# A change to a kernel

A Trainium2 kernel in Tile for eight cores. Each change is traced through the code before it is run; then its result is given, and at the end why.

## The inputs

From the reference program:

~~~python
kernel_name = 'mk_decoder_preln_d1_seqx_r4_36b8fe'
~~~

The reference program's inputs, by name, type and shape, before any split over the cores:

~~~text
x: bfloat16 [32, 256, 256]
ctx_768: bfloat16 [32, 77, 192]
L0_attn_Wq: bfloat16 [64, 256]
L0_attn_Wk: bfloat16 [64, 256]
L0_attn_Wphi: bfloat16 [64]
L0_attn_Wy_w: bfloat16 [256, 256]
L0_attn_Wy_b: bfloat16 [256]
L0_attn_We_w: bfloat16 [256, 64]
L0_attn_We_b: bfloat16 [256]
L0_xattn_Wq: bfloat16 [256, 256]
L0_xattn_bq: bfloat16 [256]
L0_xattn_Wk: bfloat16 [192, 256]
L0_xattn_bk: bfloat16 [256]
L0_xattn_Wv: bfloat16 [192, 256]
L0_xattn_bv: bfloat16 [256]
L0_xattn_Wo: bfloat16 [256, 256]
L0_xattn_bo: bfloat16 [256]
L0_ffn_Wr: bfloat16 [256, 8]
L0_ffn_br: bfloat16 [8]
L0_ffn_W1: bfloat16 [8, 256, 512]
L0_ffn_b1: bfloat16 [8, 512]
L0_ffn_W2: bfloat16 [8, 512, 256]
L0_ffn_b2: bfloat16 [8, 256]
~~~

## The kernel

This version passes the check below.

~~~python
import numpy as np
import ml_dtypes
import concourse.tile as tile
from concourse import mybir
BF = mybir.dt.bfloat16
F32 = mybir.dt.float32
ALU = mybir.AluOpType
AF = mybir.ActivationFunctionType
AX = mybir.AxisListType
CORES = ("core_a", "core_b", "hbm")
NB = 4
C = 256
A = 64
NK = 77
CH = 16
NPOOL = 8
def input_shard_spec():
    return {"x": (CORES, None, None), "ctx_768": (CORES, None, None)}
def _np_consts():
    ident = np.eye(128, dtype=np.float32)
    gm = np.zeros((128, 128), np.float32)
    for g in range(2):
        gm[g * 64:(g + 1) * 64, g::2] = 1.0
    hm = np.zeros((128, 8), np.float32)
    for h in range(8):
        hm[h * 16:(h + 1) * 16, h] = 1.0
    negE = np.zeros((16, 16, NK), np.float32)
    for h in range(16):
        negE[h, h, :] = -1.0
    selE = np.zeros((8, 8, 128), np.float32)
    for e in range(8):
        selE[e, e, :] = 1.0
    iota8 = np.tile(np.arange(8, dtype=np.float32), (128, 1))
    return ident, gm, hm, negE, selE, iota8
def kernel(tc, ins, outs):
    nc = tc.nc
    out = outs[0]
    V, S, G, T, SY = nc.vector, nc.scalar, nc.gpsimd, nc.tensor, nc.sync
    ident_n, gm_n, hm_n, negE_n, selE_n, iota_n = _np_consts()
    b16 = ml_dtypes.bfloat16
    def inl(name, arr, dt=b16):
        return nc.inline_tensor(np.ascontiguousarray(arr.astype(dt)), name=name)
    from contextlib import ExitStack
    with ExitStack() as st:
        E = st.enter_context
        cp = E(tc.sbuf_pool(name="const", bufs=1))
        wk = E(tc.sbuf_pool(name="work", bufs=2))
        zp = E(tc.sbuf_pool(name="zp", bufs=3))
        ep = E(tc.sbuf_pool(name="ep", bufs=4))
        etp = E(tc.sbuf_pool(name="etp", bufs=5))
        w3 = E(tc.sbuf_pool(name="w3", bufs=3))
        hp = E(tc.sbuf_pool(name="hp", bufs=1))
        p_tr = E(tc.psum_pool(name="p_tr", bufs=2))
        p_s = E(tc.psum_pool(name="p_s", bufs=1))
        p_a = E(tc.psum_pool(name="p_a", bufs=1))
        p_b = E(tc.psum_pool(name="p_b", bufs=1))
        p_y = E(tc.psum_pool(name="p_y", bufs=1))
        p_big = E(tc.psum_pool(name="p_big", bufs=2))
        def small(shape, dt, name, pool=None):
            return (pool or p_a).tile(shape, dt, name=name, tag="m")
        def cload(name, arr, shape, dt=BF, ndt=b16, eng=None):
            t = cp.tile(list(shape), dt, name=name)
            d = inl(name + "_d", arr, ndt)
            (eng or SY).dma_start(out=t[:], in_=d[:])
            return t
        ident = cload("ident", ident_n, (128, 128))
        identf = cload("identf", ident_n, (128, 128), F32, np.float32)
        xb = []
        for b in range(NB):
            t = cp.tile([128, 2, C], BF, name=f"xb{b}")
            SY.dma_start(out=t[:], in_=ins["x"][b].rearrange("(t p) c -> p t c", p=128))
            xb.append(t)
        wqk = cp.tile([128, C], BF, name="wqk")
        SY.dma_start(out=wqk[0:64, :], in_=ins["L0_attn_Wq"][:, :])
        SY.dma_start(out=wqk[64:128, :], in_=ins["L0_attn_Wk"][:, :])
        wy = cp.tile([128, 2, C], BF, name="wy")
        SY.dma_start(out=wy[:], in_=ins["L0_attn_Wy_w"][:, :].rearrange("(t p) c -> p t c", p=128))
        we = cp.tile([128, 2, 2, A], BF, name="we")
        for g in range(2):
            SY.dma_start(out=we[:, :, g, :], in_=ins["L0_attn_We_w"][:, :].rearrange("(t p) a -> p t a", p=128))
        wsel = cp.tile([128, 32], BF, name="wsel")
        V.memset(wsel[:], 0.0)
        SY.dma_start(out=wsel[0:64, 0:1], in_=ins["L0_attn_Wphi"][:].rearrange("(a o) -> a o", o=1))
        SY.dma_start(out=wsel[64:128, 1:2], in_=ins["L0_attn_Wphi"][:].rearrange("(a o) -> a o", o=1))
        yb = cp.tile([2, C], BF, name="yb")
        SY.dma_start(out=yb[0:1, :], in_=ins["L0_attn_Wy_b"][:].rearrange("(o c) -> o c", o=1))
        SY.dma_start(out=yb[1:2, :], in_=ins["L0_attn_We_b"][:].rearrange("(o c) -> o c", o=1))
        gm = cload("gm", gm_n, (128, 128))
        hm = cload("hm", hm_n, (128, 8))
        negE = cload("negE", negE_n, (16, 16, NK))
        selE = cload("selE", selE_n, (8, 8, 128))
        iota8 = cload("iota8", iota_n, (128, 8), F32, np.float32)
        xwq = cp.tile([128, 2, C], BF, name="xwq")
        SY.dma_start(out=xwq[:], in_=ins["L0_xattn_Wq"][:, :].rearrange("(t p) c -> p t c", p=128))
        xwk = cp.tile([96, 2, C], BF, name="xwk")
        SY.dma_start(out=xwk[:], in_=ins["L0_xattn_Wk"][:, :].rearrange("(t p) c -> p t c", p=96))
        xwv = cp.tile([96, 2, C], BF, name="xwv")
        SY.dma_start(out=xwv[:], in_=ins["L0_xattn_Wv"][:, :].rearrange("(t p) c -> p t c", p=96))
        xwo = cp.tile([128, 2, C], BF, name="xwo")
        SY.dma_start(out=xwo[:], in_=ins["L0_xattn_Wo"][:, :].rearrange("(t p) c -> p t c", p=128))
        cols = cp.tile([128, 3, 2], BF, name="cols")
        for k, nm in enumerate(("L0_xattn_bq", "L0_xattn_bk", "L0_xattn_bv")):
            for t_ in range(2):
                SY.dma_start(out=cols[:, k, t_:t_ + 1], in_=ins[nm][t_ * 128:(t_ + 1) * 128].rearrange("(p o) -> p o", o=1))
        bo = cp.tile([1, C], BF, name="bo")
        SY.dma_start(out=bo[:], in_=ins["L0_xattn_bo"][:].rearrange("(o c) -> o c", o=1))
        ctx = cp.tile([NK, NB, 192], BF, name="ctx")
        SY.dma_start(out=ctx[:], in_=ins["ctx_768"][:, :, :].rearrange("b k d -> k b d"))
        wr = cp.tile([128, 2, 8], BF, name="wr")
        SY.dma_start(out=wr[:], in_=ins["L0_ffn_Wr"][:, :].rearrange("(t p) e -> p t e", p=128))
        brr = cp.tile([1, 8], BF, name="brr")
        SY.dma_start(out=brr[:], in_=ins["L0_ffn_br"][:].rearrange("(o c) -> o c", o=1))
        b2 = cp.tile([8, C], BF, name="b2")
        SY.dma_start(out=b2[:], in_=ins["L0_ffn_b2"][:, :])
        w1 = cp.tile([128, 8, 2, 512], BF, name="w1")
        w2 = cp.tile([128, 8, 4, C], BF, name="w2")
        ones_row = cp.tile([2, 128], BF, name="ones_row")
        V.memset(ones_row[:], 1.0)
        cneg = cp.tile([128, 128], BF, name="cneg")
        V.memset(cneg[:], -0.5e-4)
        epsq = cp.tile([128, 1], F32, name="epsq")
        V.memset(epsq[:], 1e-8)
        epsln = cp.tile([128, 2], F32, name="epsln")
        V.memset(epsln[:], 1e-5)
        mhalf = cp.tile([128, 2], F32, name="mhalf")
        V.memset(mhalf[:], -0.5)
        mone = cp.tile([128, 1], F32, name="mone")
        V.memset(mone[:], -1.0)
        wqT = cp.tile([128, 2, 2, A], BF, name="wqT")
        wkT = cp.tile([128, 2, 2, A], BF, name="wkT")
        for cc in range(2):
            ps = small([128, 128], BF, "ps_w")
            T.transpose(ps[:], wqk[:, cc * 128:(cc + 1) * 128], ident[:])
            for g in range(2):
                V.tensor_copy(wqT[:, cc, g, :], ps[:, 0:64])
                V.tensor_copy(wkT[:, cc, g, :], ps[:, 64:128])
        wyT = cp.tile([128, 2, C], BF, name="wyT")
        for dt_ in range(2):
            for cc in range(2):
                ps = small([128, 128], BF, "ps_w")
                T.transpose(ps[:], wy[:, dt_, cc * 128:(cc + 1) * 128], ident[:])
                V.tensor_copy(wyT[:, cc, dt_ * 128:(dt_ + 1) * 128], ps[:])
        weT = cp.tile([128, C], BF, name="weT")
        for ct in range(2):
            ps = small([128, 128], BF, "ps_w")
            T.transpose(ps[:], we[:, ct].rearrange("p g a -> p (g a)"), ident[:])
            V.tensor_copy(weT[:, ct * 128:(ct + 1) * 128], ps[:])
        ball = cp.tile([128, C], F32, name="ball")
        ps = small([128, C], F32, "ps_w")
        T.matmul(ps[:], lhsT=cneg[:], rhs=weT[:], start=True, stop=False)
        T.matmul(ps[:], lhsT=ones_row[0:2, 0:128], rhs=yb[:], start=False, stop=True)
        V.tensor_copy(ball[:], ps[:])
        colsf = cp.tile([128, 3, 2], F32, name="colsf")
        V.tensor_copy(colsf[:], cols[:])
        bqs = cp.tile([128, 2], F32, name="bqs")
        V.tensor_scalar(out=bqs[:], in0=cols[:, 0, :], scalar1=0.25, scalar2=None, op0=ALU.mult)
        bo2 = cp.tile([1, C], BF, name="bo2")
        ps = small([1, C], F32, "ps_w")
        for cc in range(2):
            T.matmul(ps[:], lhsT=cols[:, 2, cc:cc + 1], rhs=xwo[:, cc, :], start=(cc == 0), stop=False)
        T.matmul(ps[:], lhsT=ones_row[0:1, 0:1], rhs=bo[:], start=False, stop=True)
        V.tensor_copy(bo2[:], ps[:])
        def layernorm(src, dst, nm):
            st_ = wk.tile([128, 6], F32, name=f"st{nm}", tag="ln_st")
            mv = wk.tile([128, 2], F32, name=f"mv{nm}", tag="ln_mv")
            rs = wk.tile([128, 1], F32, name=f"rs{nm}", tag="ln_rs")
            mr = wk.tile([128, 1], F32, name=f"mr{nm}", tag="ln_mr")
            V.bn_stats(out=st_[:], in_=src)
            V.bn_aggr(out=mv[:], in_=st_[:])
            G.tensor_tensor(out=rs[:], in0=mv[:, 1:2], in1=epsln[:, 0:1], op=ALU.add)
            G.tensor_tensor(out=rs[:], in0=rs[:], in1=mhalf[:, 0:1], op=ALU.pow)
            G.tensor_tensor(out=mr[:], in0=mv[:, 0:1], in1=rs[:], op=ALU.mult)
            G.tensor_tensor(out=mr[:], in0=mr[:], in1=mone[:], op=ALU.mult)
            G.tensor_scalar(out=dst, in0=src, scalar1=rs[:, 0:1], scalar2=mr[:, 0:1], op0=ALU.mult, op1=ALU.add)
        def transp(src, pool=None):
            ps = small([128, 2, 128], BF, "ps_t", pool)
            for cc in range(2):
                T.transpose(ps[:, cc, :], src[:, cc * 128:(cc + 1) * 128], ident[:])
            return ps
        kbd = {}
        vaug = {}
        qkv = {}
        x1s = {}
        sTs = {}
        eTs = {}
        every = [nc.dram_tensor(f"every{n}", [8, 128, C], BF) for n in range(2 * NB)]
        def stage_w(e):
            SY.dma_start(out=w1[:, e], in_=ins["L0_ffn_W1"][e].rearrange("(t p) f -> p t f", p=128))
            SY.dma_start(out=w2[:, e], in_=ins["L0_ffn_W2"][e].rearrange("(t p) c -> p t c", p=128))
            r = wk.tile([128, 512], BF, name="w1row", tag="w1row")
            SY.dma_start(out=r[:], in_=ins["L0_ffn_W1"][e, 255:256, :].to_broadcast([128, 512]))
            yield
            yield
            V.tensor_tensor(out=w1[:, e], in0=w1[:, e], in1=r[:, None, :].to_broadcast([128, 2, 512]), op=ALU.subtract)
            SY.dma_start(out=w1[127:128, e, 1, :], in_=ins["L0_ffn_b1"][e:e + 1, :])
            yield
        def stage_kv(b):
            ps = small([96, 2, NK + 1], BF, "ps_c", p_y)
            for t_ in range(2):
                T.transpose(ps[:, t_, 0:NK], ctx[:, b, t_ * 96:(t_ + 1) * 96], ident[0:NK, 0:NK])
            yield
            cT = wk.tile([96, 2, NK], BF, name="cT")
            V.tensor_copy(cT[:], ps[:, :, 0:NK])
            kT = wk.tile([128, 2, NK], BF, name="kT")
            ps_ = small([128, 2 * NK + C], F32, "ps_k", p_y)
            ps = ps_[:, 0:2 * NK].rearrange("p (h k) -> p h k", k=NK)
            for hh in range(2):
                for t_ in range(2):
                    T.matmul(ps[:, hh, :], lhsT=xwk[:, t_, hh * 128:(hh + 1) * 128], rhs=cT[:, t_, :], start=(t_ == 0), stop=(t_ == 1))
            psv = ps_[0:NK, 2 * NK:2 * NK + C]
            for t_ in range(2):
                T.matmul(psv, lhsT=cT[:, t_, :], rhs=xwv[:, t_, :], start=(t_ == 0), stop=(t_ == 1))
            yield
            for hh in range(2):
                V.tensor_scalar(out=kT[:, hh, :], in0=ps[:, hh, :], scalar1=colsf[:, 1, hh:hh + 1], scalar2=None, op0=ALU.add)
            va = wk.tile([NK, 16, 17], BF, name="va")
            V.memset(va[:, :, 16:17], 1.0)
            V.tensor_copy(va[:, :, 0:16], psv.rearrange("k (h d) -> k h d", d=16))
            vaug[b] = va
            yield
            kb = wk.tile([128, 2, 8, NK], BF, name="kbd")
            for hh in range(2):
                G.tensor_tensor(out=kb[:, hh], in0=kT[:, hh, None, :].to_broadcast([128, 8, NK]),
                                in1=hm[:, :, None].to_broadcast([128, 8, NK]), op=ALU.mult)
                yield
            kbd[b] = kb
        def stage_a(b):
            xT = wk.tile([128, 2, 2, 128], BF, name="xT1")
            xns = []
            for t_ in range(2):
                xn = wk.tile([128, C], BF, name="xn1")
                layernorm(xb[b][:, t_, :], xn[:], "1")
                xns.append(xn)
            yield
            yield
            for t_ in range(2):
                ps = transp(xns[t_], p_y)
                yield
                V.tensor_copy(xT[:, :, t_, :], ps[:])
            xf = xT[:].rearrange("p c t n -> p c (t n)")
            psqk = small([128, 2, C], F32, "ps_q", p_y)
            psq, psk = psqk[:, 0, :], psqk[:, 1, :]
            for cc in range(2):
                T.matmul(psq, lhsT=wqT[:, cc].rearrange("p g a -> p (g a)"), rhs=xf[:, cc, :], start=(cc == 0), stop=(cc == 1))
            for cc in range(2):
                T.matmul(psk, lhsT=wkT[:, cc].rearrange("p g a -> p (g a)"), rhs=xf[:, cc, :], start=(cc == 0), stop=(cc == 1))
            yield
            qf = wk.tile([128, 128], F32, name="qf")
            kk = wk.tile([128, C], BF, name="kk")
            V.tensor_copy(kk[:], psk)
            for g in range(2):
                V.tensor_copy(qf[g * 64:(g + 1) * 64, :], psq[g * 64:(g + 1) * 64, :].rearrange("p (i g) -> p i g", g=2)[:, :, g])
            vy = w3.tile([128, 2, C], BF, name="vy")
            qkv[b] = (qf, kk, vy)
            ps = small([128, 2, C], F32, "ps_vy", p_y)
            for jt in range(2):
                for cc in range(2):
                    T.matmul(ps[:, jt, :], lhsT=xf[:, cc, jt * 128:(jt + 1) * 128], rhs=wyT[:, cc, :], start=(cc == 0), stop=(cc == 1))
            yield
            V.tensor_tensor(out=vy[:], in0=ps[:], in1=ball[:, None, :].to_broadcast([128, 2, C]), op=ALU.add)
        NU = 2 * NB
        NCK = 64 // CH
        zs, es = {}, {}
        def make_z(c):
            n, ck = divmod(c, NCK)
            b, u = divmod(n, 2)
            qf, kk, _ = qkv[b]
            p0 = u * 64 + ck * CH
            z = zp.tile([128, CH, C], BF, name="z")
            zs[c] = z
            nd = (CH - NPOOL) // 4
            for st_ in range(4):
                if st_ * 4 < NPOOL:
                    h = st_ * 4
                    G.tensor_tensor(out=z[:, h:h + 4, :], in0=kk[:, None, :].to_broadcast([128, 4, C]),
                                    in1=qf[:, p0 + h:p0 + h + 4, None].to_broadcast([128, 4, C]), op=ALU.add)
                for h in range(NPOOL + st_ * nd, NPOOL + (st_ + 1) * nd):
                    V.tensor_scalar(out=z[:, h, :], in0=kk[:], scalar1=qf[:, p0 + h:p0 + h + 1], scalar2=0.0, op0=ALU.add, op1=ALU.max)
                if st_ == 3:
                    V.tensor_scalar(out=z[:, 0:NPOOL, :], in0=z[:, 0:NPOOL, :], scalar1=0.0, scalar2=None, op0=ALU.max)
                yield
        def sqrt(c):
            z = zs.pop(c)
            e = ep.tile([128, CH, 2, 128], BF, name="e")
            es[c] = e
            S.activation(e[:].rearrange("p a b c -> p (a b c)"), z[:].rearrange("p a b -> p (a b)"), AF.Sqrt, bias=epsq[:, 0:1])
        def el_pe(n, k):
            if k == 0:
                sTs[n] = p_s.tile([128, 2, 160], F32, name="sT")
                eTs[n] = []
            ck, g4 = divmod(k, CH // 4)
            if g4 == 0:
                eTs[n].append(etp.tile([128, CH, 2, 128], BF, name="eT"))
            e, eT, sT = es[n * NCK + ck], eTs[n][ck], sTs[n]
            tr = p_tr.tile([128, 4, 2, 128], BF, name="tr")
            for kk_ in range(4):
                h = g4 * 4 + kk_
                pl = ck * CH + h
                for jh in range(2):
                    T.transpose(tr[:, kk_, jh, :], e[:, h, jh, :], ident[:])
                    T.matmul(sT[:, jh, 2 * pl:2 * pl + 32], lhsT=e[:, h, jh, :], rhs=wsel[:], start=True, stop=True)
            def evac(on_act=False):
                dst = eT[:, g4 * 4:g4 * 4 + 4].rearrange("p a b c -> p (a b c)")
                src = tr[:].rearrange("p a b c -> p (a b c)")
                V.tensor_copy(dst, src)
            return evac
        def stage_sm(n):
            b, u = divmod(n, 2)
            sS = wk.tile([128, 2, 128], F32, name="sS")
            V.tensor_copy(sS[:], sTs[n][:, :, 0:128])
            sI = small([128, 2, 128], F32, "sI")
            for jh in range(2):
                T.transpose(sI[:, jh, :], sS[:, jh, :], identf[:])
            yield
            nm = wk.tile([128, 1], F32, name="nm")
            V.tensor_reduce(out=nm[:], in_=sI[:].rearrange("p a b -> p (a b)"), axis=AX.X, op=ALU.max, negate=True)
            ex = wk.tile([128, 2, 128], BF, name="ex")
            den = wk.tile([128, 1], F32, name="den")
            S.activation(ex[:].rearrange("p a b -> p (a b)"), sI[:].rearrange("p a b -> p (a b)"), AF.Exp, bias=nm[:, 0:1], accum_out=den[:])
            yield "exp"
            rden = wk.tile([128, 1], F32, name="rden")
            V.tensor_scalar(out=rden[:], in0=den[:], scalar1=1e-9, scalar2=None, op0=ALU.add)
            V.reciprocal(out=rden[:], in_=rden[:])
            xTp = small([128, 2, 128], BF, "xTp")
            for jh in range(2):
                T.transpose(xTp[:, jh, :], ex[:, jh, :], ident[:])
            yield
            exT = wk.tile([128, 2, 160], BF, name="exT")
            V.memset(exT[:, :, 128:160], 0.0)
            V.tensor_copy(exT[:, :, 0:128], xTp[:])
            pe = small([128, 160], F32, "pe")
            for pl in range(64):
                for jh in range(2):
                    T.matmul(pe[:, 2 * pl:2 * pl + 32], lhsT=eTs[n][pl // CH][:, pl % CH, jh, :], rhs=exT[:, jh, 2 * pl:2 * pl + 32], start=(jh == 0), stop=(jh == 1))
                if pl % 16 == 15:
                    yield
            vy = qkv[b][2]
            E2 = wk.tile([128, 128], BF, name="E2")
            V.tensor_tensor(out=E2[:], in0=pe[:, 0:128], in1=gm[:], op=ALU.mult)
            ps = small([128, C], F32, "ps_o")
            for jh in range(2):
                T.matmul(ps[:], lhsT=exT[:, jh, 0:128], rhs=vy[:, jh, :], start=(jh == 0), stop=False)
            T.matmul(ps[:], lhsT=E2[:], rhs=weT[:], start=False, stop=True)
            yield
            x1 = w3.tile([128, C], F32, name="x1")
            V.scalar_tensor_tensor(out=x1[:], in0=ps[:], scalar=rden[:, 0:1], in1=xb[b][:, u, :], op0=ALU.mult, op1=ALU.add)
            x1s[n] = x1
            xn = wk.tile([128, C], BF, name="xn2")
            layernorm(x1[:], xn[:], "2")
            yield
            yield
            pt = transp(xn)
            yield
            xT = wk.tile([128, 2, 128], BF, name="xT2")
            V.tensor_copy(xT[:], pt[:])
            ps = small([128, 2, 128], F32, "ps_xq")
            for hh in range(2):
                for cc in range(2):
                    T.matmul(ps[:, hh, :], lhsT=xwq[:, cc, hh * 128:(hh + 1) * 128], rhs=xT[:, cc, :], start=(cc == 0), stop=(cc == 1))
            yield
            qT = wk.tile([128, 2, 128], BF, name="qT")
            for hh in range(2):
                V.tensor_scalar(out=qT[:, hh, :], in0=ps[:, hh, :], scalar1=0.25, scalar2=bqs[:, hh:hh + 1], op0=ALU.mult, op1=ALU.add)
            mq = wk.tile([128, 16], BF, name="mq")
            for hh in range(2):
                pss = []
                for h4 in range(2):
                    ps = p_big.tile([128, 4, NK], F32, name="ps_sm", tag="big")
                    T.matmul(ps[:], lhsT=qT[:, hh, :], rhs=kbd[b][:, hh, h4 * 4:h4 * 4 + 4, :], start=True, stop=True)
                    pss.append(ps)
                yield
                for h4 in range(2):
                    V.tensor_reduce(out=mq[:, hh * 8 + h4 * 4:hh * 8 + h4 * 4 + 4], in_=pss[h4][:], axis=AX.X, op=ALU.max)
            ps = small([16, 128], BF, "ps_mt")
            T.transpose(ps[:], mq[:], ident[:])
            yield
            mT = wk.tile([16, 128], BF, name="mT")
            V.tensor_copy(mT[:], ps[:])
            yield "exp"
            PT = hp.tile([NK, 16, 128], BF, name="PT")
            for h4 in range(4):
                ps = p_big.tile([NK, 4, 128], F32, name="ps_sT", tag="big")
                for k in range(4):
                    h = h4 * 4 + k
                    T.matmul(ps[:, k, :], lhsT=kbd[b][:, h // 8, h % 8, :], rhs=qT[:, h // 8, :], start=True, stop=False)
                    T.matmul(ps[:, k, :], lhsT=negE[:, h, :], rhs=mT[:], start=False, stop=True)
                S.activation(PT[:, h4 * 4:h4 * 4 + 4, :], ps[:], AF.Exp)
                yield
            yield "done"
            ps = p_big.tile([128, 16, 17], F32, name="ps_av", tag="big")
            for h in range(16):
                T.matmul(ps[:, h, :], lhsT=PT[:, h, :], rhs=vaug[b][:, h, :], start=True, stop=True)
            yield
            rd = wk.tile([128, 16], F32, name="rd")
            V.reciprocal(out=rd[:], in_=ps[:, :, 16])
            at = wk.tile([128, C], BF, name="at")
            V.tensor_tensor(out=at[:].rearrange("p (h d) -> p h d", d=16), in0=ps[:, :, 0:16],
                            in1=rd[:, :, None].to_broadcast([128, 16, 16]), op=ALU.mult)
            pt = transp(at, p_b)
            yield
            aT = wk.tile([128, 2, 128], BF, name="aT")
            V.tensor_copy(aT[:], pt[:])
            ps = small([128, C], F32, "ps_wo", p_b)
            for cc in range(2):
                T.matmul(ps[:], lhsT=aT[:, cc, :], rhs=xwo[:, cc, :], start=(cc == 0), stop=False)
            T.matmul(ps[:], lhsT=ones_row[0:1, 0:128], rhs=bo2[:], start=False, stop=True)
            yield
            x2 = w3.tile([128, C], F32, name="x2")
            V.tensor_tensor(out=x2[:], in0=ps[:], in1=x1[:], op=ALU.add)
            xn = wk.tile([128, C], BF, name="xn3")
            layernorm(x2[:], xn[:], "3")
            yield
            yield
            pt = transp(xn, p_b)
            yield
            xT = wk.tile([128, 2, 128], BF, name="xT3")
            V.tensor_copy(xT[:], pt[:])
            V.memset(xn[:, 255:256], 1.0)
            ps = small([128, 8], F32, "ps_r", p_b)
            for cc in range(2):
                T.matmul(ps[:], lhsT=xT[:, cc, :], rhs=wr[:, cc, :], start=(cc == 0), stop=False)
            T.matmul(ps[:], lhsT=ones_row[0:1, 0:128], rhs=brr[:], start=False, stop=True)
            yield
            lg = wk.tile([128, 8], F32, name="lg")
            V.tensor_copy(lg[:], ps[:])
            m8 = wk.tile([128, 8], F32, name="m8")
            i8 = wk.tile([128, 8], mybir.dt.uint32, name="i8")
            V.max_with_indices(out_max=m8[:], out_indices=i8[:], in_=lg[:])
            nm = wk.tile([128, 1], F32, name="rnm")
            V.tensor_scalar(out=nm[:], in0=m8[:, 0:1], scalar1=-1.0, scalar2=None, op0=ALU.mult)
            ifl = wk.tile([128, 1], F32, name="ifl")
            V.tensor_copy(ifl[:], i8[:, 0:1])
            oh = wk.tile([128, 8], BF, name="oh")
            V.tensor_scalar(out=oh[:], in0=iota8[:], scalar1=ifl[:, 0:1], scalar2=None, op0=ALU.is_equal)
            pt = small([128, 2, 128], BF, "ps_t3", p_b)
            T.transpose(pt[0:8, 0, :], oh[:], ident[:])
            T.transpose(pt[:, 1, :], xn[:, 128:256], ident[:])
            yield
            oneT = wk.tile([8, 128], BF, name="oneT")
            V.tensor_copy(oneT[:], pt[0:8, 0, :])
            V.tensor_copy(xT[:, 1, :], pt[:, 1, :])
            mb = hp.tile([128, 8, 128], BF, name="mb")
            xm = hp.tile([128, 8, 2, 128], BF, name="xm")
            pms = []
            for e4 in range(2):
                pm = p_big.tile([128, 4, 128], F32, name="ps_mb", tag="big")
                for k in range(4):
                    T.matmul(pm[:, k, :], lhsT=selE[:, e4 * 4 + k, :], rhs=oneT[:], start=True, stop=True)
                pms.append(pm)
            yield
            for e4 in range(2):
                V.tensor_copy(mb[:, e4 * 4:e4 * 4 + 4, :], pms[e4][:])
                yield
            for e in range(8):
                G.tensor_tensor(out=xm[:, e], in0=xT[:], in1=mb[:, e, None, :].to_broadcast([128, 2, 128]), op=ALU.mult)
                if e % 4 == 3:
                    yield
            yield "gelu"
            hT = hp.tile([128, 8, 4, 128], BF, name="hT")
            for e in range(8):
                ph = p_big.tile([128, 4, 128], F32, name="ph", tag="big")
                for ft in range(4):
                    for cc in range(2):
                        T.matmul(ph[:, ft, :], lhsT=w1[:, e, cc, ft * 128:(ft + 1) * 128], rhs=xm[:, e, cc, :], start=(cc == 0), stop=(cc == 1))
                S.activation(hT[:, e], ph[:], AF.Gelu)
                yield
            yield "done"
            pr = wk.tile([128, 8], F32, name="pr")
            sm = wk.tile([128, 1], F32, name="sm")
            S.activation(pr[:], lg[:], AF.Exp, bias=nm[:, 0:1], accum_out=sm[:])
            yield "done"
            wgt = wk.tile([128, 1], F32, name="wgt")
            V.reciprocal(out=wgt[:], in_=sm[:])
            y = small([128, C], F32, "y", p_y)
            T.matmul(y[:], lhsT=oneT[:], rhs=b2[:], start=True, stop=False)
            for e in range(8):
                for ft in range(4):
                    T.matmul(y[:], lhsT=hT[:, e, ft, :], rhs=w2[:, e, ft, :], start=False, stop=(e == 7 and ft == 3))
                if e % 2:
                    yield
            ob = wk.tile([128, C], BF, name="ob")
            V.scalar_tensor_tensor(out=ob[:], in0=y[:], scalar=wgt[:, 0:1], in1=x2[:], op0=ALU.mult, op1=ALU.add)
            ev = every[n]
            with tc.collective(replica_groups=[list(range(8))], shared_outs=[ev[:]], sems=1) as cc:
                (recv,) = cc.sems
                inc = cc.remote_dma_broadcast_einops(ev[:], ob[:], remote_sem=recv, repeat="R p f -> S R p f")
                cc.wait_inc(recv, inc, acquire=[ev[:]])
            ov = out[:, :, :].rearrange("(r b) (t p) c -> b t r p c", b=NB, p=128)
            SY.dma_start(out=ov[b, u], in_=ev[:])
            yield
        def go(g):
            for r in g:
                yield
                if r is not None:
                    return
        def chain(*gs):
            for g in gs:
                yield from g
        def take(it, k=1):
            for _ in range(k):
                next(it, None)
        def drain(it):
            for _ in it:
                pass
        E_ = mybir.EngineType
        with tc.manual_schedule(engines={E_.Activation, E_.DVE, E_.PE, E_.Pool}):
            drain(stage_a(0))
            for c in range(2):
                drain(make_z(c))
                sqrt(c)
            for c in (2, 3):
                drain(make_z(c))
            units = {}
            for n in range(NU + 3):
                bg = []
                if n - 1 in units:
                    bg.append((go(units[n - 1]), 14))
                if n - 2 in units:
                    bg.append((go(units[n - 2]), 15))
                q = []
                if n - 3 in units:
                    q.append(go(units[n - 3]))
                if n % 2 == 0 and n < NU:
                    q.append(stage_kv(n // 2))
                    if n // 2 + 1 < NB:
                        q.append(stage_a(n // 2 + 1))
                bg.append((chain(*q), 18))
                if n < 2:
                    bg.append((chain(*[stage_w(e) for e in range(n * 4, n * 4 + 4)]), 12))
                zg = None
                if n + 1 < NU:
                    zg = chain(make_z(4 * n + 4), make_z(4 * n + 5))
                ev = None
                cnt = [0] * len(bg)
                for k in range(16):
                    if n < NU:
                        if k == 0:
                            sqrt(4 * n + 2)
                            sqrt(4 * n + 3)
                        e2 = el_pe(n, k)
                    for i, (g, m) in enumerate(bg):
                        want = -(-(k + 1) * m // 16)
                        take(g, want - cnt[i])
                        cnt[i] = want
                    if zg is not None:
                        take(zg, 1 if k < 8 else 0)
                        if k == 6:
                            sqrt(4 * n + 4)
                        if k == 10:
                            sqrt(4 * n + 5)
                    if ev:
                        ev()
                    ev = e2 if n < NU else None
                if ev:
                    ev()
                for g, _ in bg:
                    drain(g)
                zg = iter(())
                if n + 1 < NU:
                    zg = chain(make_z(4 * n + 6), make_z(4 * n + 7))
                if n < NU:
                    units[n] = stage_sm(n)
                    take(units[n])
                if n - 2 in units:
                    for _ in go(units[n - 2]):
                        take(zg)
                if n - 1 in units:
                    for _ in go(units[n - 1]):
                        take(zg)
                if n - 2 in units:
                    drain(go(units[n - 2]))
                if n < NU:
                    drain(go(units[n]))
                drain(zg)
~~~

## The check

Each version is built for the chip and then run in the instruction-level simulator with its race detector on. The run must end, and the outputs must be finite and agree with the reference within bounds. A version can fail by a data race, a semaphore race, a deadlock, NaN or inf, wrong values, a read of memory that it has not written, or a refusal by the build. The simulator fills memory that was never written with NaN and refuses most reads of bytes that still belong to an earlier tile. Tile gives a tile its slot at its first write; tiles of one tag take their slots in the order in which the code first writes them, while other ready work may be reordered; a deadlock over slots is found when the kernel is built.

## Change 1, to the kernel above

~~~diff
--- before.py
+++ after.py
@@ -13,6 +13,8 @@
 A = 64
 NK = 77
 CH = 16
+WP = 64
+NCL = 4
 NPOOL = 8
 def input_shard_spec():
     return {"x": (CORES, None, None), "ctx_768": (CORES, None, None)}
@@ -24,10 +26,10 @@
     hm = np.zeros((128, 8), np.float32)
     for h in range(8):
         hm[h * 16:(h + 1) * 16, h] = 1.0
-    negE = np.zeros((16, 16, NK), np.float32)
+    negE = np.zeros((128, 16, NK), np.float32)
     for h in range(16):
         negE[h, h, :] = -1.0
-    selE = np.zeros((8, 8, 128), np.float32)
+    selE = np.zeros((128, 8, 128), np.float32)
     for e in range(8):
         selE[e, e, :] = 1.0
     iota8 = np.tile(np.arange(8, dtype=np.float32), (128, 1))
@@ -46,8 +48,8 @@
         cp = E(tc.sbuf_pool(name="const", bufs=1))
         wk = E(tc.sbuf_pool(name="work", bufs=2))
         zp = E(tc.sbuf_pool(name="zp", bufs=3))
-        ep = E(tc.sbuf_pool(name="ep", bufs=4))
-        etp = E(tc.sbuf_pool(name="etp", bufs=5))
+        ep = E(tc.sbuf_pool(name="ep", bufs=3))
+        etp = E(tc.sbuf_pool(name="etp", bufs=6))
         w3 = E(tc.sbuf_pool(name="w3", bufs=3))
         hp = E(tc.sbuf_pool(name="hp", bufs=1))
         p_tr = E(tc.psum_pool(name="p_tr", bufs=2))
@@ -78,7 +80,7 @@
         we = cp.tile([128, 2, 2, A], BF, name="we")
         for g in range(2):
             SY.dma_start(out=we[:, :, g, :], in_=ins["L0_attn_We_w"][:, :].rearrange("(t p) a -> p t a", p=128))
-        wsel = cp.tile([128, 32], BF, name="wsel")
+        wsel = cp.tile([128, WP], BF, name="wsel")
         V.memset(wsel[:], 0.0)
         SY.dma_start(out=wsel[0:64, 0:1], in_=ins["L0_attn_Wphi"][:].rearrange("(a o) -> a o", o=1))
         SY.dma_start(out=wsel[64:128, 1:2], in_=ins["L0_attn_Wphi"][:].rearrange("(a o) -> a o", o=1))
@@ -87,8 +89,8 @@
         SY.dma_start(out=yb[1:2, :], in_=ins["L0_attn_We_b"][:].rearrange("(o c) -> o c", o=1))
         gm = cload("gm", gm_n, (128, 128))
         hm = cload("hm", hm_n, (128, 8))
-        negE = cload("negE", negE_n, (16, 16, NK))
-        selE = cload("selE", selE_n, (8, 8, 128))
+        negE = cload("negE", negE_n, (128, 16, NK))
+        selE = cload("selE", selE_n, (128, 8, 128))
         iota8 = cload("iota8", iota_n, (128, 8), F32, np.float32)
         xwq = cp.tile([128, 2, C], BF, name="xwq")
         SY.dma_start(out=xwq[:], in_=ins["L0_xattn_Wq"][:, :].rearrange("(t p) c -> p t c", p=128))
@@ -108,10 +110,11 @@
         SY.dma_start(out=ctx[:], in_=ins["ctx_768"][:, :, :].rearrange("b k d -> k b d"))
         wr = cp.tile([128, 2, 8], BF, name="wr")
         SY.dma_start(out=wr[:], in_=ins["L0_ffn_Wr"][:, :].rearrange("(t p) e -> p t e", p=128))
-        brr = cp.tile([1, 8], BF, name="brr")
-        SY.dma_start(out=brr[:], in_=ins["L0_ffn_br"][:].rearrange("(o c) -> o c", o=1))
-        b2 = cp.tile([8, C], BF, name="b2")
-        SY.dma_start(out=b2[:], in_=ins["L0_ffn_b2"][:, :])
+        brr = cp.tile([128, 8], BF, name="brr")
+        SY.dma_start(out=brr[:], in_=ins["L0_ffn_br"][:].rearrange("(o c) -> o c", o=1).to_broadcast([128, 8]))
+        b2 = cp.tile([128, C], BF, name="b2")
+        V.memset(b2[:], 0.0)
+        SY.dma_start(out=b2[0:8, :], in_=ins["L0_ffn_b2"][:, :])
         w1 = cp.tile([128, 8, 2, 512], BF, name="w1")
         w2 = cp.tile([128, 8, 4, C], BF, name="w2")
         ones_row = cp.tile([2, 128], BF, name="ones_row")
@@ -154,12 +157,22 @@
         V.tensor_copy(colsf[:], cols[:])
         bqs = cp.tile([128, 2], F32, name="bqs")
         V.tensor_scalar(out=bqs[:], in0=cols[:, 0, :], scalar1=0.25, scalar2=None, op0=ALU.mult)
-        bo2 = cp.tile([1, C], BF, name="bo2")
+        bo2 = cp.tile([128, C], BF, name="bo2")
+        V.memset(bo2[:], 0.0)
+        one0 = cp.tile([128, 128], BF, name="one0")
+        V.memset(one0[:], 0.0)
+        V.memset(one0[0:1, :], 1.0)
+        mqs, ohs = [], []
+        for k in range(2):
+            mqs.append(cp.tile([128, 128], BF, name=f"mq{k}"))
+            V.memset(mqs[k][:], 0.0)
+            ohs.append(cp.tile([128, 128], BF, name=f"oh{k}"))
+            V.memset(ohs[k][:], 0.0)
         ps = small([1, C], F32, "ps_w")
         for cc in range(2):
             T.matmul(ps[:], lhsT=cols[:, 2, cc:cc + 1], rhs=xwo[:, cc, :], start=(cc == 0), stop=False)
         T.matmul(ps[:], lhsT=ones_row[0:1, 0:1], rhs=bo[:], start=False, stop=True)
-        V.tensor_copy(bo2[:], ps[:])
+        V.tensor_copy(bo2[0:1, :], ps[:])
         def layernorm(src, dst, nm):
             st_ = wk.tile([128, 6], F32, name=f"st{nm}", tag="ln_st")
             mv = wk.tile([128, 2], F32, name=f"mv{nm}", tag="ln_mv")
@@ -250,7 +263,7 @@
             V.tensor_copy(kk[:], psk)
             for g in range(2):
                 V.tensor_copy(qf[g * 64:(g + 1) * 64, :], psq[g * 64:(g + 1) * 64, :].rearrange("p (i g) -> p i g", g=2)[:, :, g])
-            vy = w3.tile([128, 2, C], BF, name="vy")
+            vy = wk.tile([128, 2, C], BF, name="vy")
             qkv[b] = (qf, kk, vy)
             ps = small([128, 2, C], F32, "ps_vy", p_y)
             for jt in range(2):
@@ -286,7 +299,7 @@
             S.activation(e[:].rearrange("p a b c -> p (a b c)"), z[:].rearrange("p a b -> p (a b)"), AF.Sqrt, bias=epsq[:, 0:1])
         def el_pe(n, k):
             if k == 0:
-                sTs[n] = p_s.tile([128, 2, 160], F32, name="sT")
+                sTs[n] = p_s.tile([128, 2, 128 + WP], F32, name="sT")
                 eTs[n] = []
             ck, g4 = divmod(k, CH // 4)
             if g4 == 0:
@@ -298,12 +311,21 @@
                 pl = ck * CH + h
                 for jh in range(2):
                     T.transpose(tr[:, kk_, jh, :], e[:, h, jh, :], ident[:])
-                    T.matmul(sT[:, jh, 2 * pl:2 * pl + 32], lhsT=e[:, h, jh, :], rhs=wsel[:], start=True, stop=True)
-            def evac(on_act=False):
-                dst = eT[:, g4 * 4:g4 * 4 + 4].rearrange("p a b c -> p (a b c)")
-                src = tr[:].rearrange("p a b c -> p (a b c)")
-                V.tensor_copy(dst, src)
+                    T.matmul(sT[:, jh, 2 * pl:2 * pl + WP], lhsT=e[:, h, jh, :], rhs=wsel[:], start=True, stop=True)
+            def evac():
+                V.tensor_copy(eT[:, g4 * 4:g4 * 4 + 4].rearrange("p a b c -> p (a b c)"), tr[:].rearrange("p a b c -> p (a b c)"))
             return evac
+        def el(n):
+            ev = None
+            for k in range(16):
+                e2 = el_pe(n, k)
+                if ev:
+                    ev()
+                ev = e2
+                if k < 15:
+                    yield
+            ev()
+            yield
         def stage_sm(n):
             b, u = divmod(n, 2)
             sS = wk.tile([128, 2, 128], F32, name="sS")
@@ -325,13 +347,13 @@
             for jh in range(2):
                 T.transpose(xTp[:, jh, :], ex[:, jh, :], ident[:])
             yield
-            exT = wk.tile([128, 2, 160], BF, name="exT")
-            V.memset(exT[:, :, 128:160], 0.0)
+            exT = wk.tile([128, 2, 128 + WP], BF, name="exT")
+            V.memset(exT[:, :, 128:128 + WP], 0.0)
             V.tensor_copy(exT[:, :, 0:128], xTp[:])
-            pe = small([128, 160], F32, "pe")
+            pe = small([128, 128 + WP], F32, "pe")
             for pl in range(64):
                 for jh in range(2):
-                    T.matmul(pe[:, 2 * pl:2 * pl + 32], lhsT=eTs[n][pl // CH][:, pl % CH, jh, :], rhs=exT[:, jh, 2 * pl:2 * pl + 32], start=(jh == 0), stop=(jh == 1))
+                    T.matmul(pe[:, 2 * pl:2 * pl + WP], lhsT=eTs[n][pl // CH][:, pl % CH, jh, :], rhs=exT[:, jh, 2 * pl:2 * pl + WP], start=(jh == 0), stop=(jh == 1))
                 if pl % 16 == 15:
                     yield
             vy = qkv[b][2]
@@ -361,7 +383,7 @@
             qT = wk.tile([128, 2, 128], BF, name="qT")
             for hh in range(2):
                 V.tensor_scalar(out=qT[:, hh, :], in0=ps[:, hh, :], scalar1=0.25, scalar2=bqs[:, hh:hh + 1], op0=ALU.mult, op1=ALU.add)
-            mq = wk.tile([128, 16], BF, name="mq")
+            mq = mqs[n % 2]
             for hh in range(2):
                 pss = []
                 for h4 in range(2):
@@ -371,10 +393,10 @@
                 yield
                 for h4 in range(2):
                     V.tensor_reduce(out=mq[:, hh * 8 + h4 * 4:hh * 8 + h4 * 4 + 4], in_=pss[h4][:], axis=AX.X, op=ALU.max)
-            ps = small([16, 128], BF, "ps_mt")
+            ps = small([128, 128], BF, "ps_mt")
             T.transpose(ps[:], mq[:], ident[:])
             yield
-            mT = wk.tile([16, 128], BF, name="mT")
+            mT = wk.tile([128, 128], BF, name="mT")
             V.tensor_copy(mT[:], ps[:])
             yield "exp"
             PT = hp.tile([NK, 16, 128], BF, name="PT")
@@ -403,7 +425,7 @@
             ps = small([128, C], F32, "ps_wo", p_b)
             for cc in range(2):
                 T.matmul(ps[:], lhsT=aT[:, cc, :], rhs=xwo[:, cc, :], start=(cc == 0), stop=False)
-            T.matmul(ps[:], lhsT=ones_row[0:1, 0:128], rhs=bo2[:], start=False, stop=True)
+            T.matmul(ps[:], lhsT=one0[:], rhs=bo2[:], start=False, stop=True)
             yield
             x2 = w3.tile([128, C], F32, name="x2")
             V.tensor_tensor(out=x2[:], in0=ps[:], in1=x1[:], op=ALU.add)
@@ -418,11 +440,10 @@
             V.memset(xn[:, 255:256], 1.0)
             ps = small([128, 8], F32, "ps_r", p_b)
             for cc in range(2):
-                T.matmul(ps[:], lhsT=xT[:, cc, :], rhs=wr[:, cc, :], start=(cc == 0), stop=False)
-            T.matmul(ps[:], lhsT=ones_row[0:1, 0:128], rhs=brr[:], start=False, stop=True)
+                T.matmul(ps[:], lhsT=xT[:, cc, :], rhs=wr[:, cc, :], start=(cc == 0), stop=(cc == 1))
             yield
             lg = wk.tile([128, 8], F32, name="lg")
-            V.tensor_copy(lg[:], ps[:])
+            V.tensor_tensor(out=lg[:], in0=ps[:], in1=brr[:], op=ALU.add)
             m8 = wk.tile([128, 8], F32, name="m8")
             i8 = wk.tile([128, 8], mybir.dt.uint32, name="i8")
             V.max_with_indices(out_max=m8[:], out_indices=i8[:], in_=lg[:])
@@ -430,14 +451,14 @@
             V.tensor_scalar(out=nm[:], in0=m8[:, 0:1], scalar1=-1.0, scalar2=None, op0=ALU.mult)
             ifl = wk.tile([128, 1], F32, name="ifl")
             V.tensor_copy(ifl[:], i8[:, 0:1])
-            oh = wk.tile([128, 8], BF, name="oh")
-            V.tensor_scalar(out=oh[:], in0=iota8[:], scalar1=ifl[:, 0:1], scalar2=None, op0=ALU.is_equal)
+            oh = ohs[n % 2]
+            V.tensor_scalar(out=oh[:, 0:8], in0=iota8[:], scalar1=ifl[:, 0:1], scalar2=None, op0=ALU.is_equal)
             pt = small([128, 2, 128], BF, "ps_t3", p_b)
-            T.transpose(pt[0:8, 0, :], oh[:], ident[:])
+            T.transpose(pt[:, 0, :], oh[:], ident[:])
             T.transpose(pt[:, 1, :], xn[:, 128:256], ident[:])
             yield
-            oneT = wk.tile([8, 128], BF, name="oneT")
-            V.tensor_copy(oneT[:], pt[0:8, 0, :])
+            oneT = wk.tile([128, 128], BF, name="oneT")
+            V.tensor_copy(oneT[:], pt[:, 0, :])
             V.tensor_copy(xT[:, 1, :], pt[:, 1, :])
             mb = hp.tile([128, 8, 128], BF, name="mb")
             xm = hp.tile([128, 8, 2, 128], BF, name="xm")
@@ -452,7 +473,7 @@
                 V.tensor_copy(mb[:, e4 * 4:e4 * 4 + 4, :], pms[e4][:])
                 yield
             for e in range(8):
-                G.tensor_tensor(out=xm[:, e], in0=xT[:], in1=mb[:, e, None, :].to_broadcast([128, 2, 128]), op=ALU.mult)
+                V.tensor_tensor(out=xm[:, e], in0=xT[:], in1=mb[:, e, None, :].to_broadcast([128, 2, 128]), op=ALU.mult)
                 if e % 4 == 3:
                     yield
             yield "gelu"
@@ -510,7 +531,7 @@
                 sqrt(c)
             for c in (2, 3):
                 drain(make_z(c))
-            units = {}
+            units, els = {}, {0: el(0)}
             for n in range(NU + 3):
                 bg = []
                 if n - 1 in units:
@@ -527,17 +548,18 @@
                 bg.append((chain(*q), 18))
                 if n < 2:
                     bg.append((chain(*[stage_w(e) for e in range(n * 4, n * 4 + 4)]), 12))
+                nel = 16 if n == 0 else 16 - NCL
+                if n < NU:
+                    bg.insert(0, (els[n], nel))
                 zg = None
                 if n + 1 < NU:
                     zg = chain(make_z(4 * n + 4), make_z(4 * n + 5))
-                ev = None
                 cnt = [0] * len(bg)
                 for k in range(16):
                     if n < NU:
                         if k == 0:
                             sqrt(4 * n + 2)
                             sqrt(4 * n + 3)
-                        e2 = el_pe(n, k)
                     for i, (g, m) in enumerate(bg):
                         want = -(-(k + 1) * m // 16)
                         take(g, want - cnt[i])
@@ -546,29 +568,29 @@
                         take(zg, 1 if k < 8 else 0)
                         if k == 6:
                             sqrt(4 * n + 4)
-                        if k == 10:
+                        if k == 12:
                             sqrt(4 * n + 5)
-                    if ev:
-                        ev()
-                    ev = e2 if n < NU else None
-                if ev:
-                    ev()
                 for g, _ in bg:
                     drain(g)
-                zg = iter(())
+                zg = eg = iter(())
                 if n + 1 < NU:
                     zg = chain(make_z(4 * n + 6), make_z(4 * n + 7))
+                    eg = els[n + 1] = el(n + 1)
                 if n < NU:
                     units[n] = stage_sm(n)
                     take(units[n])
-                if n - 2 in units:
-                    for _ in go(units[n - 2]):
-                        take(zg)
-                if n - 1 in units:
-                    for _ in go(units[n - 1]):
-                        take(zg)
+                steps = 0
+                for w in (n - 2, n - 1):
+                    if w in units:
+                        for _ in go(units[w]):
+                            take(zg)
+                            if steps % 2 and steps < 2 * NCL:
+                                take(eg)
+                            steps += 1
                 if n - 2 in units:
                     drain(go(units[n - 2]))
                 if n < NU:
                     drain(go(units[n]))
                 drain(zg)
+                if n + 1 < NU:
+                    take(eg, NCL - min(steps // 2, NCL))
~~~

### Trace

1. Hunks in order.
- Constants `WP = 64`, `NCL = 4`; `negE`, `selE` get 128 rows.
- `ep` goes 4 to 3 buffers, `etp` 5 to 6.
- `wsel` is 64 columns wide.
- `brr` becomes a 128-partition broadcast; `b2` is zero-filled with rows 0:8 loaded.
- `bo2`, `one0`, `mqs`, `ohs` are new or widened constants.
- `vy` moves from `w3` (3 slots) to `wk` (2).
- `sT`, `exT`, `pe` are 192 columns wide.
- A generator `el(n)` replaces the direct `el_pe` and `evac` calls.
- `mq`, `mT`, `oh`, `oneT` become 128 wide or tall.
- The router bias moves from a matmul to `V.tensor_tensor`.
- `xm` moves from Pool to Vector.
- The driver runs 4 steps of `el(n+1)` in the tail of trip n, and one `sqrt` moves from k=10 to k=12.

2. PSUM shapes. `sT` is 2·192·4 = 1536 bytes and `pe` is 768, both within a 2 KiB bank. The pools sum to 2+1+1+1+1+2 = 8 banks. The last slice starts at 2·63 = 126 and ends at 190, inside 192. `exT[:, :, 128:128 + WP]` is zeroed, so the wide reads find written bytes.

3. Does a wider overlapping write spoil earlier `pe` columns? Pair pl writes 2pl..2pl+63, first with start, then accumulating over the same 64 columns. The next pair starts at 2pl+2, so columns 2pl and 2pl+1 stay final. The start clears bits and not data, as the Trainium skill's PSUM page says, and no older group accumulates again. `sT` uses only start=True, and 0:128 is fully written by pl=63.

4. SBUF, in bytes per partition padded to 32.
- Constants through `w2`: 51904. `ones_row`, `cneg` and four small columns: 640, giving 52544. `wqT`, `wkT`, `wyT`, `weT`, `ball`: 3584, giving 56128. `colsf`, `bqs`: 64. `bo2` 512, `one0` 256, `mqs` and `ohs` 1024. Sum 57984.
- `zp`, `ep`, `etp`: 12 · 8192 = 98304.
- `hp`: 4096+2048+4096+8192 = 18432.
- `w3`: `x1` and `x2`, 3 slots each, 6144.
- `wk`: 15968 per slot, including `kbd` 2464, `exT` 768 and `vy` 1024; twice is 31936.

The total is 212800. The skill's SBUF page leaves 224 − 16, about 208 KiB. It fits with almost nothing to spare; keeping `vy` in `w3` would have exceeded the limit.

5. Is `vy` with two slots overwritten, or does it close a cycle? `vy[2]` reuses the slot of `vy[0]`, whose last reader is unit 1 in trip 2. That unit reaches `ps_o` at its sixth step: ceil(14(k+1)/16) = 6 at k=5. In trip 2 `q` holds `stage_kv(1)` with 5 yields, then `stage_a(2)`, which writes `vy` at step 12: ceil(18(k+1)/16) = 12 at k=9. The read precedes the write. In trip 4 unit 1's final part adds 5 steps ahead in `q`, so the write is later still, while the reader stays at k=5.

6. `ep` with 3 slots, middle trip n. At k=0 `sqrt(4n+2)` takes the slot of e[4n−1], whose readers were drained. `sqrt(4n+3)` takes e[4n], read by `el_pe(n, 0..3)`, issued in the previous tail. At k=6 `sqrt(4n+4)` takes e[4n+1]: el steps 5..8 mean 4 takes, ceil(12(k+1)/16) = 4 at k=4. At k=12 `sqrt(4n+5)` takes e[4n+2]: 8 takes are reached at k=9. All readers come first.

7. First trip, n=0. e0, e1, e2 fill the slots, and `sqrt(3)` is written before `el_pe(0, 0..3)` reads e0. Does this close a cycle? ScalarE waits for PE to finish those four. PE needs e0 (done) and `tr` slots: tr 3 needs evac 1, issued at el step 2. Vector work before it is evac 0, `make_z(4)` and `stage_kv`; z4 takes z1's slot, freed by `sqrt(1)`. None needs `sqrt(3)`. Next, `sqrt(4)` at k=6 waits for `el_pe(0, 7)`, which needs evac 5. Vector by then also runs `make_z(5)`, whose slot is z2's, freed by `sqrt(2)` ahead on the ScalarE queue. `stage_a(1)` uses no ScalarE. No cycle, as these readers need nothing queued behind the waiting `sqrt` on ScalarE. `sqrt(5)` at k=12 follows the e2 readers at k=8..11.

8. `etp` with 6 slots. Unit n's four tiles plus eT(n+1,0) and (n+1,1) fill it. eT(n+1,2) is first written by evac 8, at the tenth el step, which is 6 takes and k=6. eT(n,0) is last read at unit n's second step, k=1. eT(n+1,3) falls at k=12, after eT(n,1) read at the third step. Closed.

9. `sT` has one slot and the tail now writes the next unit's. `take(units[n])` issues `V.tensor_copy(sS[:], sTs[n][:, :, 0:128])` before any `take(eg)`. Step 16 of `el` issues both remaining evacuations, and `drain(g)` finishes it before that copy.

10. Tail counts. n=0: steps=0, so take 4. n=1: unit 0 gives 5 yields, takes at steps 1 and 3, remainder 4−2 = 2. n=2 on: `go(units[n-2])` gives 9 yields, takes at 1, 3, 5, 7, remainder 0. Always four, so 12 more complete 16. Data: e[4n+4] was assigned at k=6, and e[4n+2] is assigned at k=0 before the takes. For n=7 `eg` is empty.

11. Widened operands. `mq` columns 16..127 stay zero from the memset, so `mT` rows 16..127 are zero, as are the `negE` rows. `oh` writes only 0:8, so `oneT` rows 8 and up are zero against zero `selE` and `b2` rows; nothing multiplies unwritten NaN. `one0` has ones only in row 0 and `bo2` only row 0 nonzero, the same bias. Alternating tiles `mqs[n % 2]` and `ohs[n % 2]` are rewritten two units later, after their transposes in each queue, with Tile tracking the dependencies.

12. Router bias: `lg` = PSUM + `brr` has one PSUM input and one SBUF input, legal for VectorE; the wr group now stops at cc=1. The `xm` operands are both SBUF, starting at partition 0, so the quadrant hazard on the VectorE page does not arise. `xm` is first written after the earlier unit's Gelu matmuls were issued.

13. Weighing. No fault survives. The riskiest accesses are `sqrt(3)` reusing e0 in trip 0, closed by `el_pe(0, 0..3)` needing nothing behind it on ScalarE, and the thin SBUF margin. The forecast is that the version passes, with residual doubt on those two.

Verdict before the run: it passes the check (chance of passing: 83 in 100).

### Result

The version passed the check.

## Why change 1 passed

A near version deadlocked:

~~~text
concourse.bass_interp.DeadlockException: Deadlock detected!
Tile w1row_1250 (needed by I-1251, InstDMACopy from kernel.py::204) is waiting for a slot of tag 'w1row' (without tag= or offset=, a tile's tag is its name) of pool 'work' (bufs=2); all of that tag's slots are held by w1row_1156, w1row_951.
Tile eT_902 (needed by I-942, InstTensorCopy from kernel.py::316) is waiting for a slot of tag 'eT' (without tag= or offset=, a tile's tag is its name) of pool 'etp' (bufs=5); all of that tag's slots are held by eT_380, eT_491, eT_616, eT_715, eT_830.
[cut]
~~~

From that version to this one:

~~~diff
--- before.py
+++ after.py
@@ -15,5 +15,5 @@
 CH = 16
 WP = 64
-NCL = 5
+NCL = 4
 NPOOL = 8
 def input_shard_spec():
@@ -49,6 +49,6 @@
         wk = E(tc.sbuf_pool(name="work", bufs=2))
         zp = E(tc.sbuf_pool(name="zp", bufs=3))
-        ep = E(tc.sbuf_pool(name="ep", bufs=4))
-        etp = E(tc.sbuf_pool(name="etp", bufs=5))
+        ep = E(tc.sbuf_pool(name="ep", bufs=3))
+        etp = E(tc.sbuf_pool(name="etp", bufs=6))
         w3 = E(tc.sbuf_pool(name="w3", bufs=3))
         hp = E(tc.sbuf_pool(name="hp", bufs=1))
@@ -569,5 +569,5 @@
                         if k == 6:
                             sqrt(4 * n + 4)
-                        if k == 10:
+                        if k == 12:
                             sqrt(4 * n + 5)
                 for g, _ in bg:
~~~

The weak place is the `eT` slots when `el(n+1)` starts before unit n has read its own four tiles. Manual scheduling keeps Vector in code order, and Tile (settled rule) gives a slot at first write, here the copy in `evac`. Unit n's four tiles and eT(n+1,0) take five slots. eT(n+1,1) is first written by evac 4, in `el` step 6.

In the near version, `NCL = 5` puts step 6 at k=0, because ceil(11/16) = 1. `bg.insert(0, ...)` places it before unit n's steps. eT(n,0) is freed only after the `pe` matmuls, and those need `V.tensor_copy(exT[:, :, 0:128], xTp[:])`, which stands behind evac 4 on Vector. With five slots this is a cycle. The message shows it: the copy I-942 waits for eT_902 while five `eT` tiles are held. The pairing with evac 4 is likely, as the message names no unit. The `w1row` wait is likely a consequence, since its Vector subtract queues behind.

Here `bufs=6` gives evac 4 a free slot. `NCL = 4` alone would only move it to k=1, still ahead of the `exT` copy (not run). evac 8 falls at k=6, after unit n's second step at k=1. `ep` at 3 pays for the slot.

On a chip. No chip run of this version is shown, and a pass in the simulator leaves that open.

The trace in hindsight. The forecast was right, and step 8 decided it: six slots, evac 8 at k=6, eT(n,0) read at k=1; all recounted and correct. It did not say that five slots would close a cycle, and step 13 ranked other places as riskier.

Step 7 is false in "tr 3 needs evac 1, issued at el step 2": `el` step 2 issues evac 0, and evac 1 comes at step 3. Its conclusion stands, since evac 1 still needs nothing from `sqrt(3)`.

The byte total of step 4 recounts to 212800, just within the limit of about 208 KiB. The pass settles both doubts of step 13, for the build and the simulator.

To carry over. When work of the next unit is pulled ahead on an engine held to code order, count the slots of each tag at the first write of each new tile, and check that the release of the oldest tile does not depend on an instruction queued later on that same engine.
